# A change to a kernel

A Trainium2 kernel in Tile. Each change is traced through the code before it is run; then its result is given, and at the end why.

## The inputs

From the reference program:

~~~python
kernel_name = 'mk_gnn_resnorm_d4_gnn_r16_d47cf1'
~~~

The reference program's inputs, by name, type and shape:

~~~text
x: float32 [6250, 64]
src: int32 [106250]
dst: int32 [106250]
edge_type_16: int32 [106250]
edge_type_8: int32 [106250]
L0_gnn_weight: float32 [16, 64, 64]
L1_gnn_beta: float32 [1]
L2_gnn_W_l: float32 [64, 384]
L2_gnn_W_r: float32 [64, 384]
L2_gnn_att: float32 [6, 64]
L2_gnn_bias: float32 [64]
L3_gnn_W: float32 [2, 64, 64]
L3_gnn_coeff: float32 [8, 2]
L3_gnn_h_bias: float32 [64]
L3_gnn_loop_weight: float32 [64, 64]
~~~

## The kernel

This version passes the check below. Parts that the changes do not touch are left out, as marked.

~~~python
# ... lines 1 to 3 stand in the diff
import concourse.tile as tile
from concourse import mybir
from concourse.masks import make_identity
F32 = mybir.dt.float32
F16 = mybir.dt.float16
BF16 = mybir.dt.bfloat16
I32 = mybir.dt.int32
AF = mybir.ActivationFunctionType
OP = mybir.AluOpType
AX = mybir.AxisListType
PSUM = bass.MemoryType.PSUM
DRAM = bass.MemoryType.DRAM
N = 6250
E = 106250
D = 64
W = 125
NG = N // W
TJ = 18
EG = TJ * 128
RG = 7
RW = RG * TJ
NR = (NG + RG - 1) // RG
NT = NG * TJ
BS = 170
NB = E // BS
PAD = EG + 128
R0 = 16
R3 = 8
H = 6
BIG = 1e30
EPS = 1e-5
C1 = 130
SELU_S = 1.0507009873554804934193349852946
SELU_A = 1.6732632423543772848170429916717
LO = [0, 4, 10, 18, 24, 31, 38, 44, 51, 59, 66, 72, 80, 87, 94, 101, 108, 115]
HI = [11, 19, 28, 36, 44, 52, 61, 69, 76, 85, 92, 101, 109, 117, 124, 124, 124, 124]
WW = [(20, 24, 28, 32, 18)[j // 4] for j in range(TJ)]
WJ = [min(max((LO[j] + HI[j] + 1 - WW[j]) // 2, 0), W - WW[j]) for j in range(TJ)]
NQ = (TJ + 3) // 4
RUNS = [(0, 4, 0, 2), (4, 4, 22, 7), (8, 4, 49, 7), (12, 3, 79, 7), (15, 3, 93, 0)]
RJ = [w + d * t for _, n, w, d in RUNS for t in range(n)]
assert all(r <= w and w + n <= r + 32 and r + 32 <= W for r, w, n in zip(RJ, WJ, WW))
NBT = (NG + 3) // 4
NO = 6
TS = NBT + NO
# ... lines 49 to 54 stand in the diff
    p = np.arange(128)
    j = p % TJ
    c = np.zeros((128, 32), np.float32)
    c[:, 0] = 128 * j
    c[:, 1] = np.array(WJ)[j]
    c[:, 2] = (np.array(WJ) + np.array(WW))[j] - 1
    c[:, 5] = p
    for r in range(NR):
        c[:, 8 + r] = W * (RG * r + p // TJ)
    c[:NG, 16] = W * np.arange(NG)
    c[:, 3] = np.array(RJ)[j]
    c[64:, 4] = p[64:] % 32
    sel = np.zeros((W, TJ, 2, 64), np.float16)
    for t in range(TJ):
        for m in range(32):
            sel[RJ[t] + m, t, 0, m] = 1
            sel[RJ[t] + m, t, 1, 32 + m] = 1
    return {"c_col": c, "c_sel": sel}
def stage(inputs, small=False):
    f = {k: np.ascontiguousarray(np.asarray(v)) for k, v in inputs.items()}
    pad = np.zeros((PAD, 4), f["src"].dtype)
    pad[:, 1] = 1 << 20
    ed = np.stack([f["src"], f["dst"], f["edge_type_16"], f["edge_type_8"]], axis=1)
    a = {
        "x": f["x"],
        "edges": np.concatenate([ed, pad], axis=0),
        "dst": np.concatenate([f["dst"], pad[:512, 1]]),
# ... lines 82 to 103 left out
def bcast(ap, p):
    return bass.AP(tensor=ap.tensor, offset=ap.offset, ap=[[0, p]] + list(ap.ap))
def alloc(k):
    nc, i, cp = k.nc, k.i, k.cp
# ... lines 108 to 115 left out
    k.zero = cp.tile([1, 512], F16, name="zero")
    nc.vector.memset(k.zero, 0.0)
    k.sti = cp.tile([128, NR], I32, name="sti")
    k.idx = cp.tile([128, NT], I32, name="idx")
    k.rell = cp.tile([128, NG, 4 * NQ], F16, name="rell")
    nc.vector.memset(k.rell, -1.0)
# ... lines 122 to 129 left out
    k.slrow = k.dp.tile([NG, NBT * 128], F16, name="slrow")
    k.srrow = k.dp.tile([NG, SG], F16, name="srrow")
    k.relrow = k.dp.tile([NT, 128], F16, name="relrow")
    k.strow = k.dp.tile([NT, 128], BF16, name="strow")
# ... lines 134 to 141 left out
    k.tab1 = k.dp.tile([N, C1], F16, name="tab1")
    k.tab2 = k.dp.tile([N, 128], F16, name="tab2")
    k.tab3 = k.dp.tile([N, 128], F32, name="tab3")
def prologue(k):
    tc, nc, i = k.tc, k.nc, k.i
    c0 = k.c0
# ... lines 148 to 184 left out
    ad = k.dp.tile([NG], F32, name="ad")
# ... lines 186 to 198 left out
    st = c0.tile([128, NR], F32, name="st")
    nc.vector.tensor_scalar(st, a7, k.ccol[:, 0:1], float(E), op0=OP.add, op1=OP.min)
    nc.vector.tensor_scalar(st, st, 4.0, None, op0=OP.mult)
    nc.vector.tensor_copy(k.sti, st)
    k.key0 = c0.tile([128, NT], F32, name="key0")
def prep(k, r):
    nc, i, pp = k.nc, k.i, k.pp
    n = min(RW, NT - r * RW)
    t0 = r * RW
# ... lines 208 to 239 left out
    nc.sync.dma_start(k.relrow[t0:t0 + n], rw[:n])
    nc.sync.dma_start(k.strow[t0:t0 + n], sb[:n])
# ... lines 242 to 244 left out
    nc.vector.tensor_copy(k.idx[:, t0:t0 + n], pt[:, 0, :n])
    nc.vector.tensor_copy(k.rel[:, t0:t0 + n], pt[:, 1, :n])
    nc.vector.tensor_copy(k.key0[:, t0:t0 + n], pt[:, 2, :n])
    nc.vector.tensor_scalar(k.rell[:, r * RG:r * RG + n // TJ, :TJ],
# ... lines 249 to 257 left out
    nc.vector.tensor_scalar(v[:, 2, :n], k.rel[:, t0:t0 + n], 1.0, None, op0=OP.add)
    src, sg, tb = pt[:, 0, :n], f[:, 0, :n], f[:, 1, :n]
    nc.vector.tensor_scalar(sg, src, -(W - 1) / 2.0, 1.0 / W, op0=OP.add, op1=OP.mult)
    nc.vector.tensor_scalar(sg, sg, RND, -RND, op0=OP.add, op1=OP.add)
    nc.vector.tensor_copy(v[:, 0, :n], sg)
    nc.vector.scalar_tensor_tensor(v[:, 1, :n], sg, -float(W), src, op0=OP.mult, op1=OP.add)
# ... lines 264 to 267 left out
    nc.vector.tensor_scalar(c[:, 2, :n], k.rel[:, t0:t0 + n], 0.0, None, op0=OP.is_ge)
    nc.vector.scalar_tensor_tensor(c[:, 3, :n], sg, 1.0, c[:, 2, :n], op0=OP.add, op1=OP.mult)
def bucket(k, g):
    nc, wp = k.nc, k.bp
    r, t0 = divmod(g * TJ, RW)
    v = k.vals[r][:, :, t0:t0 + TJ]
    c = k.ecol[r][:, :, t0:t0 + TJ]
    ob = wp.tile([128, TJ, NG], F16, name="ob")
    nc.vector.tensor_tensor(ob, k.io[:, None, 1:NG + 1].to_broadcast([128, TJ, NG]),
                            c[:, 3, :, None].to_broadcast([128, TJ, NG]), op=OP.is_equal)
    C = [k.pc.tile([128, TJ // 2, NG], F32, name=f"C{h}", tag=f"c{h}") for h in range(2)]
    hj = TJ // 2
    for h in range(2):
        nc.tensor.matmul(C[h], k.tri, ob[:, h * hj:(h + 1) * hj], start=True, stop=False,
                         skip_group_check=True)
    for j in range(TJ - 1):
        for h in range(2):
            j0 = max(j + 1, h * hj)
            m = (h + 1) * hj - j0
            if m > 0:
                nc.tensor.matmul(C[h][:, j0 - h * hj:hj], k.one,
                                 ob[:, j:j + 1].to_broadcast([128, m, NG]), start=False,
                                 stop=False, skip_group_check=True)
# ... lines 291 to 317 left out
    nc.vector.scalar_tensor_tensor(to, to, float(NBT), c[:, 1], op0=OP.add, op1=OP.subtract)
# ... lines 319 to 324 left out
    nc.vector.tensor_tensor(ot, k.io[:, None, 1:TS + 1].to_broadcast([128, TJ, TS]),
                            ti[:, :, None].to_broadcast([128, TJ, TS]), op=OP.is_equal)
    yield
    ov4 = wp.tile([128, TJ, 4, TS], F16, name="ov4")
    for a in range(4):
        nc.vector.tensor_tensor(ov4[:, :, a], ot, v[:, a, :, None].to_broadcast([128, TJ, TS]),
# ... lines 331 to 333 left out
    for j in range(TJ):
        nc.scalar.activation(op[:, j], k.io[:, :128], AF.Abs, bias=pi[:, j:j + 1])
        if j % 6 == 5:
            nc.scalar.activation(op[:, j - 5:j + 1], op[:, j - 5:j + 1], AF.Relu, bias=1.0,
                                 scale=-1.0)
# ... lines 339 to 347 left out
    nc.vector.scalar_tensor_tensor(k.idx2[:, g], pl[:, 0, NBT:], float(W), pv[:, 0, NBT:],
# ... lines 349 to 355 left out
    nc.sync.dma_start(k.slrow[g].rearrange("(t p) -> t p", p=128), rw[:NBT])
    nc.sync.dma_start(k.srrow[g].rearrange("(t p) -> t p", p=128), rw[TS:])
    yield
def onehots(k, wp, rel, name, bufs=2):
    o = wp.tile([128, 5, W, 4], F16, name=name, bufs=bufs)
    k.nc.vector.tensor_tensor(
        o, k.io4[:, None].to_broadcast([128, 5, W, 4]),
        rel.rearrange("p (q t) -> p q t", t=4)[:, :, None, :].to_broadcast([128, 5, W, 4]),
        op=OP.is_equal)
    return o
def gather(k, g, table, cols, dt, tag):
    G = k.gp.tile([128, TJ, cols], dt, name=tag)
# ... lines 368 to 373 left out
def rsqrt(k, wp, out, v, eps):
# ... lines 375 to 378 left out
    nc.scalar.activation(c[:, 1:2], c[:, 1:2], AF.Exp, scale=-0.5)
# ... lines 380 to 391 left out
def layer0(k, g):
    nc, wp = k.nc, k.wp
    G0 = gather(k, g, k.i["x"], D, F32, "g0")
    for _ in range(10):
# ... lines 396 to 399 left out
    A = [k.pA.tile([128, 512], F32, name=f"A{b}", tag="a") for b in range(4)]
    for b in range(4):
        nc.tensor.matmul(A[b], k.zero[:, :128], k.zero, start=True, stop=False,
                         skip_group_check=True)
    for j in range(TJ):
# ... lines 405 to 409 left out
        b, o = divmod(w, 512)
        n0 = min(n, 512 - o)
        nc.tensor.matmul(A[b][:, o:o + n0], G[:, j].rearrange("p a d -> p (a d)"), oh[:, :n0],
                         start=False, stop=False, skip_group_check=True)
        if n0 < n:
            nc.tensor.matmul(A[b + 1][:, :n - n0], G[:, j].rearrange("p a d -> p (a d)"),
                             oh[:, n0:n], start=False, stop=False, skip_group_check=True)
# ... lines 417 to 419 left out
    for b in range(4):
        src = A[b].rearrange("p (d r) -> p r d", r=R0)
        nc.scalar.copy(S[:, :, 32 * b:32 * b + 32], src)
# ... lines 423 to 436 left out
    c = wp.tile([W, 4], F32, name="c1")
# ... lines 438 to 442 left out
    t = k.T1[:, g]
# ... lines 444 to 449 left out
def slot_loads(k, g, rows):
    nc, lp = k.nc, k.lp
    sl = lp.tile([W, NBT * 128], F16, name="sl")
# ... lines 453 to 463 left out
def layer1(k, g):
    nc, wp = k.nc, k.wp
    G = k.gp.tile([128, TS, C1], F16, name="g1")
    overflow(k, g, G[:, NBT:], k.tab1[:, :])
    sl, sr = slot_loads(k, g, True)
    for _ in range(3):
        yield
    os_ = wp.tile([W, NBT * 128], F16, name="os1")
    nc.vector.tensor_scalar(os_, sl, k.ccol[:W, 5:6], None, op0=OP.is_equal)
    x = k.xs[:, g, None, :].to_broadcast([W, 2, D])
# ... lines 474 to 486 left out
    for c0 in range(0, NBT, 3):
        c1 = min(NBT, c0 + 3)
        gp = k.pg.tile([128, 3, C1], F32, name="gps", tag="g")
        for t in range(c0, c1):
            for i in range(4):
                b = 4 * t + i
                o = gp[32 * i:32 * i + 32, t - c0]
                if b < NG:
                    nc.tensor.matmul(o, os_[:, 32 * b:32 * b + 32], k.T1[:, b], start=True,
                                     stop=True, skip_group_check=True)
                else:
                    nc.tensor.matmul(o, k.zero[:, :32], k.zero[:, :C1], start=True, stop=True,
                                     skip_group_check=True)
        nc.scalar.copy(G[:, c0:c1], gp[:, :c1 - c0])
        yield
    GT = wp.tile([128, TS, 128], F16, name="GT")
    for c0 in range(0, TS, 8):
        c1 = min(TS, c0 + 8)
        gp = k.pt.tile([128, 8, 128], F16, name="gpT", tag="t")
        for j in range(c0, c1):
            nc.tensor.transpose(gp[:, j - c0], G[:, j, 0:128], k.idh)
        if c0 == 8:
            nc.vector.tensor_copy(GT[:, c0:c1], gp[:, :c1 - c0])
        else:
            nc.scalar.copy(GT[:, c0:c1], gp[:, :c1 - c0])
# ... lines 512 to 537 left out
    nc.vector.tensor_mul(X, X, nr[:, :, None].to_broadcast([128, TS, D]))
    yield
    ag = k.pa.tile([W, D], F32, name="ag", tag="a")
    for c0 in range(0, TS, 4):
        c1 = min(TS, c0 + 4)
        pT = k.pT.tile([128, 4, 128], F32, name="pT", tag="p")
        for j in range(c0, c1):
            nc.tensor.transpose(pT[:, j - c0, :W], Pm[:, 128 * j:128 * j + 128], k.idf[:W, :W])
        ph = wp.tile([128, 4, W], F32, name="ph", bufs=3)
        nc.scalar.copy(ph[:, :c1 - c0], pT[:, :c1 - c0, :W])
        yield
        for j in range(c0, c1):
# ... lines 550 to 558 left out
    t = wp.tile([W, 128], F16, name="t2")
    nc.scalar.copy(t[:, 0:D], k.xs[:, g])
    nc.vector.tensor_sub(t[:, D:2 * D], k.xs[:, g], t[:, 0:D])
    nc.sync.dma_start(k.tab2[g * W:(g + 1) * W], t)
    yield
def setup2(k):
    nc, i, cp = k.nc, k.i, k.cp
    sel = k.pp.tile([W, TJ, 2, 64], F16, name="selh", bufs=1)
    nc.scalar.dma_start(sel, i["c_sel"])
    k.sel = cp.tile([W, TJ, 2, 64], BF16, name="sel")
    nc.vector.tensor_copy(k.sel, sel)
    wf = k.pp.tile([128, 3, H * D], F32, name="wf", bufs=1)
    nc.scalar.dma_start(wf[:, 0], i["wl"])
    nc.scalar.dma_start(wf[:, 1], i["wr"])
    ab = k.pp.tile([128, H * D], F32, name="ab", bufs=1)
    nc.scalar.dma_start(ab, bcast(i["att"], 128))
    nc.vector.tensor_add(wf[:, 2], wf[:, 0], wf[:, 1])
    k.WH = cp.tile([128, 3, 2, 440], F16, name="WH")
    nc.vector.memset(k.WH, 0.0)
    pr = k.pp.tile([128, H * D], F32, name="pr", bufs=1)
    v = k.pp.tile([128, 3, H], F32, name="v2s", bufs=1)
    for s in range(3):
        nc.scalar.copy(k.WH[:, s, 0, :H * D], wf[:, s])
        nc.vector.tensor_sub(k.WH[:, s, 1, :H * D], wf[:, s], k.WH[:, s, 0, :H * D])
        nc.vector.scalar_tensor_tensor(pr, wf[:, s], 0.2, ab, op0=OP.mult, op1=OP.mult)
        nc.vector.tensor_reduce(v[:, s], pr.rearrange("p (h f) -> p h f", h=H), axis=AX.X,
# ... lines 585 to 592 stand in the diff
    nc.vector.tensor_scalar(k.attc, k.attc, 0.8, None, op0=OP.mult)
    w3 = k.pp.tile([128, 3, D], F32, name="w3f", bufs=1)
    nc.scalar.dma_start(w3[:, 0:2], i["w3"])
    nc.scalar.dma_start(w3[:, 2], i["lw"])
    k.W3 = cp.tile([128, 2, 3 * D], F16, name="W3")
    w3 = w3.rearrange("p a d -> p (a d)")
    nc.vector.tensor_copy(k.W3[:, 0], w3)
    nc.vector.tensor_sub(k.W3[:, 1], w3, k.W3[:, 0])
    k.hb = cp.tile([W, D], F32, name="hb")
    nc.scalar.dma_start(k.hb, bcast(i["hb"], W))
    k.cof = cp.tile([128, 2 * R3], F32, name="cof")
    nc.scalar.dma_start(k.cof, bcast(i["coeff"], 128))
    k.b2 = cp.tile([W, D], F32, name="b2")
    nc.scalar.dma_start(k.b2, bcast(i["bias2"], W))
# ... lines 607 to 618 stand in the diff
class Blk:
    def __init__(self, k, s_, g, q):
        self.k, self.s_, self.g, self.q = k, s_, g, q
        self.js = list(range(4 * q, min(4 * q + 4, TJ)))
        self.n = 128 * len(self.js)
    def s1(self):
        k, s_, q, n, js = self.k, self.s_, self.q, self.n, self.js
        nc, wp, G = k.nc, k.wp, s_.G
        tp = k.pt.tile([128, 512], F16, name="tp", tag="t")
        for t, j in enumerate(js):
            nc.tensor.transpose(tp[:, 128 * t:128 * t + 128], G[:, j], k.idh)
        self.XT = XT = wp.tile([128, 512], F16, name="XT", bufs=3)
        nc.scalar.copy(XT[:, :n], tp[:, :n])
        nc.scalar.copy(s_.XO[:D, 512 * q:512 * q + n], tp[:D, :n])
        self.rs = []
    def s2(self, c):
        k, s_, n = self.k, self.s_, self.n
        nc, wp = k.nc, k.wp
        z = k.pz.tile([128, 512], F32, name="z", tag="z")
        nc.tensor.matmul(z[:, :n], k.WH[:, 0, 0, 128 * c:128 * c + 128], self.XT[:, :n],
                         start=True, stop=False, skip_group_check=True)
        for t, j in enumerate(self.js):
            nc.tensor.matmul(z[:, 128 * t:128 * t + 128], s_.GRW[:, j, 128 * c:128 * c + 128],
                             s_.XO[:, 128 * j:128 * j + 128], start=False,
                             stop=j == self.js[-1], skip_group_check=True)
        r = wp.tile([128, 512], F32, name="rs", bufs=6)
        nc.scalar.activation(r[:, :n], z[:, :n], AF.Relu)
        self.rs.append(r)
    def s3(self):
        k, s_ = self.k, self.s_
        for c in range(-2, 3):
            for t, j in enumerate(self.js):
                rows, o = quad(j)
                if c == -2:
                    lhs, rhs = k.WH[:, 0, 0, 384 + o:416 + o], self.XT[:, 128 * t:128 * t + 128]
                elif c == -1:
                    lhs, rhs = s_.GRW[:, j, 384 + o:416 + o], s_.XO[:, 128 * j:128 * j + 128]
                else:
# ... lines 657 to 673 stand in the diff
                          bass.AP(tensor=k.strow.tensor,
                                  offset=k.strow.offset + (g * TJ + q) * 128,
# ... lines 676 to 684 stand in the diff
    gw = wp.tile([W, 2, 440], F16, name="gw")
# ... lines 686 to 691 stand in the diff
        for s in range(2):
            nc.sync.dma_start(s_.GRW[D + 32 * s:D + 32 * s + 32, j:j + n],
                              bass.AP(tensor=grt.tensor, offset=grt.offset + w * 880 + s * 440,
# ... lines 695 to 701 stand in the diff
        for s in range(2):
# ... lines 703 to 709 stand in the diff
                         skip_group_check=True)
    for s in range(2):
        nc.tensor.matmul(es[96:128], k.WH[:, 2, s, 408:440], xw, start=s == 0, stop=s == 1,
# ... lines 713 to 733 stand in the diff
        spv = bass.AP(tensor=sp.tensor, offset=sp.offset + 6 * o,
                      ap=[list(sp.ap[0]), [6, s], [32, q], [1, H]])
        nc.vector.tensor_copy(MCv[:, o:o + s, :q, 0:H], spv)
        nc.vector.tensor_sub(MCv[:, o:o + s, :q, H:2 * H], spv, MCv[:, o:o + s, :q, 0:H])
    yield
# ... lines 739 to 749 stand in the diff
    nc.vector.tensor_add(m2, MS[:, :, 0:H], MS[:, :, H:2 * H])
    pb = wp.tile([W, 2], F32, name="pb")
    nc.vector.tensor_scalar(pb, MS[:, :, 12], -1.0, BIG, op0=OP.add, op1=OP.mult)
    nc.vector.tensor_add(m2, m2, pb[:, :, None].to_broadcast([W, 2, H]))
    m1 = wp.tile([W, H], F32, name="m1")
    nc.vector.tensor_max(m1, m2[:, 0], m2[:, 1])
    nc.vector.tensor_max(m1, m1, en[:, 0])
    nm = wp.tile([W, 2, H], BF16, name="nm")
    nc.vector.tensor_scalar(nm[:, 0], m1, -1.0, None, op0=OP.mult)
    nc.vector.scalar_tensor_tensor(nm[:, 1], m1, -1.0, nm[:, 0], op0=OP.mult, op1=OP.subtract)
    yield
    np_ = k.pt.tile([128, TJ, H], F32, name="np", tag="t")
    for j in range(TJ):
# ... lines 763 to 769 stand in the diff
    yield
    for j in range(TJ):
# ... lines 772 to 782 stand in the diff
        ppv = bass.AP(tensor=pp_.tensor, offset=pp_.offset + 6 * o,
                      ap=[list(pp_.ap[0]), [6, s], [32, q], [1, H]])
        nc.vector.tensor_scalar(pf[:, 4 * o:4 * o + s * q].rearrange("p (s q) h -> p s q h", q=q),
                                ppv, 3e4, None, op0=OP.min)
    ph = wp.tile([128, TJ, 12], F16, name="ph2")
    nc.vector.tensor_copy(ph[:, :, 0:H], pf[:, :TJ])
    nc.vector.tensor_sub(ph[:, :, H:12], pf[:, :TJ], ph[:, :, 0:H])
    yield
    ag = [k.pa.tile([128, 512], F32, name=f"ag{s}", tag="a") for s in range(2)]
    den = ag[1][:12, 256:384]
    for t in (ag[0], ag[1]):
        nc.tensor.matmul(t[:, :510], k.zero[:, :128], k.zero[:, :510], start=True, stop=False,
                         skip_group_check=True)
    for q in range(NQ):
        js = list(range(4 * q, min(4 * q + 4, TJ)))
        nt = len(js)
        n = WW[js[0]]
        oh = wp.tile([128, 4, 32, H], F16, name="oh6")
        for t, j in enumerate(js):
# ... lines 802 to 810 stand in the diff
                             stop=False, skip_group_check=True)
            for s in range(2):
                d0 = min(max(85 - w, 0), n)
                if d0:
                    nc.tensor.matmul(ag[0][:, 6 * w:6 * (w + d0)], G[:, j], po[s][:, t, :d0],
                                     start=False, stop=False, skip_group_check=True)
                if d0 < n:
                    nc.tensor.matmul(ag[1][:, 6 * (w + d0 - 85):6 * (w + n - 85)], G[:, j],
                                     po[s][:, t, d0:n], start=False, stop=False,
                                     skip_group_check=True)
        yield
    A = wp.tile([128, 2, H, W], F16, name="A2")
    for s, (d0, d1) in enumerate(((0, 85), (85, W))):
        src = ag[s][:, :6 * (d1 - d0)].rearrange("p (d h) -> p h d", h=H)
        nc.scalar.copy(A[:, 0, :, d0:d1], src)
        nc.vector.tensor_sub(A[:, 1, :, d0:d1], src, A[:, 0, :, d0:d1])
    ds_ = wp.tile([12, 128], F32, name="ds")
    nc.vector.tensor_copy(ds_, den)
# ... lines 829 to 834 stand in the diff
    nc.vector.scalar_tensor_tensor(dn[:, 0:H], dn[:, 0:H], 1e-16, dn[:, H:12], op0=OP.add,
                                   op1=OP.add)
# ... lines 837 to 843 stand in the diff
                         stop=s == 1)
    o = k.pt.tile([W, H, D], F32, name="o2", tag="t")
    for h in range(H):
        for n_, (s, s2) in enumerate(((0, 0), (0, 1), (1, 0), (1, 1))):
            nc.tensor.matmul(o[:, h], A[:, s, h], k.WH[:, 0, s2, D * h:D * h + D], start=n_ == 0,
                             stop=n_ == 3)
    yield
# ... lines 851 to 856 stand in the diff
    nc.vector.tensor_scalar(v[:, 1], v[:, 0], 0.0, None, op0=OP.min)
    nc.scalar.activation(v[:, 1], v[:, 1], AF.Exp)
# ... lines 859 to 864 stand in the diff
    yield
    x = k.xs[:, g]
    xh = wp.tile([W, 2, D], F16, name="xh3")
    nc.scalar.copy(xh[:, 0], x)
# ... lines 869 to 880 stand in the diff
    nc.vector.tensor_copy(k.Y[:, g, 0], y32)
# ... lines 882 to 923 stand in the diff
    with k.tc.tile_pool(name="cf", bufs=2) as p:
        for b in range(2):
            c = k.c2[:, b].rearrange("p g t -> p (g t)")
            for v in range(R3):
                co = k.cof[:, 2 * v + b:2 * v + b + 1]
                t = p.tile([128, NG * TS], F32, name="cft") if v else c
                nc.vector.tensor_scalar(t, et, float(v), co, op0=OP.is_equal, op1=OP.mult)
                if v:
                    nc.vector.tensor_add(c, c, t)
def layer3(k, g):
    nc, wp = k.nc, k.wp
    Go = k.gp.tile([128, NO, 128], F32, name="go")
    overflow(k, g, Go, k.tab3[:, :])
    sl = slot_loads(k, g, False)
    for _ in range(2):
        yield
    os_ = wp.tile([W, NBT * 128], F16, name="os1")
    nc.vector.tensor_scalar(os_, sl, k.ccol[:W, 5:6], None, op0=OP.is_equal)
    od = onehots(k, wp, k.rel2[:, g], "od")
    ms = wp.tile([128, TS, D], F32, name="ms")
    mh = wp.tile([128, TS, 2, D], F16, name="mh")
    A = k.pa.tile([W, 128], F32, name="A3", tag="a")
    yield
    for c0 in range(0, TS, 4):
        c1 = min(TS, c0 + 4)
        if c0 < NBT:
            gp = k.pg.tile([128, 4, 128], F32, name="g3p", tag="g")
        for t in range(c0, min(c1, NBT)):
            for i in range(4):
                b = 4 * t + i
                o = gp[32 * i:32 * i + 32, t - c0]
                if b < NG:
                    for h in range(2):
                        nc.tensor.matmul(o, os_[:, 32 * b:32 * b + 32], k.Y[:, b, h],
                                         start=h == 0, stop=h == 1, skip_group_check=True)
# ... lines 959 to 970 stand in the diff
        for t in range(c0, c1):
            nc.tensor.matmul(A, od[:, t // 4, :, t % 4], mh[:, t].rearrange("p a d -> p (a d)"), start=t == 0,
                             stop=t == TS - 1)
        yield
    y = wp.tile([W, D], F32, name="y")
    nc.vector.tensor_add(y, k.xs[:, g], A[:, 0:D])
    nc.vector.tensor_add(y, y, A[:, D:2 * D])
    yield
# ... lines 979 to 994 stand in the diff
    ne = (e + 127) // 128
    with ExitStack() as ctx:
        cp = ctx.enter_context(tc.tile_pool(name="gcp", bufs=1))
        wp = ctx.enter_context(tc.tile_pool(name="gwp", bufs=1))
        ps = ctx.enter_context(tc.tile_pool(name="gps", bufs=1, space=PSUM))
        dp = ctx.enter_context(tc.tile_pool(name="gdp", bufs=1, space=DRAM))
        tabs = [dp.tile([nd * 128, D + 2], F32, name=f"gtab{a}") for a in range(2)]
        io = cp.tile([128, 128], F32, name="gio")
        nc.gpsimd.iota(io, pattern=[[1, 128]], base=0, channel_multiplier=0,
                       allow_small_or_imprecise_dtypes=True)
        idf = cp.tile([128, 128], F32, name="gidf")
        make_identity(nc, idf)
        w0 = cp.tile([D, R0, D], F32, name="gw0")
        nc.sync.dma_start(w0.rearrange("p r o -> p (r o)"), i["w0"][0:D])
        wl = cp.tile([D, 2, H * D], F32, name="gwl")
        nc.sync.dma_start(wl[:, 0], i["wl"][0:D])
        nc.sync.dma_start(wl[:, 1], i["wr"][0:D])
        att = cp.tile([128, H * D], F32, name="gatt")
        nc.sync.dma_start(att, bcast(i["att"], 128))
        b2 = cp.tile([128, D], F32, name="gb2")
        nc.sync.dma_start(b2, bcast(i["bias2"], 128))
        w3 = cp.tile([D, 2, D], F32, name="gw3")
        nc.sync.dma_start(w3, i["w3"][0:D])
        cof = cp.tile([128, 2 * R3], F32, name="gcof")
        nc.sync.dma_start(cof, bcast(i["coeff"], 128))
        hb = cp.tile([128, D], F32, name="ghb")
# ... lines 1021 to 1096 left out
        def max_tile(heads, oh, at):
            ng = wp.tile([128, 128], F32, name="gng")
            nc.vector.tensor_scalar(ng, oh, -1.0, BIG, op0=OP.add, op1=OP.mult)
            for h in range(heads):
                m = wp.tile([128, 128], F32, name="gm")
                nc.vector.scalar_tensor_tensor(m, oh, at[:, h:h + 1], ng, op0=OP.mult, op1=OP.add)
# ... lines 1103 to 1137 left out
        def sum0(tab, dv):
            nc.vector.memset(acc, 0.0)
            with tc.For_i(0, ne * 128, 128) as ev:
                ef, xs, oh, _ = edge(tab, ev, False)
# ... lines 1142 to 1150 left out
        def sum3(tab, dv):
            nc.vector.memset(acc, 0.0)
            with tc.For_i(0, ne * 128, 128) as ev:
                ef, xs, oh, _ = edge(tab, ev, False)
# ... lines 1155 to 1183 left out
        def update2(x, y):
# ... lines 1185 to 1196 left out
            nc.vector.scalar_tensor_tensor(v[:, 0], v[:, 0], 1.0 / H, b2, op0=OP.mult, op1=OP.add)
# ... lines 1198 to 1213 left out
        for L in range(4):
            src, dst = tabs[L % 2], tabs[1 - L % 2]
            nc.vector.memset(base, 0.0)
            with tc.For_i(0, nd * 128, 128) as dv:
                (sum0, sum1, sum2, sum3)[L](src, dv)
                xr = wp.tile([128, D + 2], F32, name="gxr")
                nc.sync.dma_start(xr, src[bass.ds(dv, 128)])
# ... lines 1221 to 1231 left out
def flag(k):
    nc = k.nc
    with k.tc.tile_pool(name="fl", bufs=1) as p, \
            k.tc.tile_pool(name="flps", bufs=1, space=PSUM) as ps:
# ... lines 1236 to 1247 left out
        nc.vector.tensor_reduce(c[:, 2:3], k.cnt, axis=AX.X, op=OP.add)
        nc.vector.tensor_reduce(c[:, 3:4], k.lost[:, :k.ng], axis=AX.X, op=OP.add)
        ch = p.tile([128, 4], F16, name="fch")
        nc.vector.tensor_copy(ch, c)
        ones = p.tile([128, 1], F16, name="fo")
        nc.vector.memset(ones, 1.0)
        s = ps.tile([1, 4], F32, name="fs")
        nc.tensor.matmul(s, ones, ch, start=True, stop=True)
        f = p.tile([1, 4], F32, name="ff")
        nc.vector.tensor_copy(f, s)
        nc.vector.tensor_add(f[:, 3:4], f[:, 3:4], f[:, 0:1])
        nc.vector.tensor_add(f[:, 3:4], f[:, 3:4], f[:, 1:2])
        nc.vector.tensor_scalar(f[:, 2:3], f[:, 2:3], float(E), None, op0=OP.not_equal)
        nc.vector.tensor_add(f[:, 3:4], f[:, 3:4], f[:, 2:3])
        nc.vector.tensor_scalar(k.flag, f[:, 3:4], 1.0, None, op0=OP.min)
def run0(k, ng):
    tc = k.tc
    with tc.tile_pool(name="c0", bufs=1) as k.c0, \
            tc.tile_pool(name="ps0", bufs=2, space=PSUM) as k.ps, \
            tc.tile_pool(name="pA0", bufs=4, space=PSUM) as k.pA, \
            tc.tile_pool(name="pc0", bufs=1, space=PSUM) as k.pc, \
            tc.tile_pool(name="pp", bufs=2) as k.pp, tc.tile_pool(name="bp0", bufs=2) as k.bp, \
            tc.tile_pool(name="gp0", bufs=3) as k.gp, tc.tile_pool(name="wp0", bufs=2) as k.wp:
        prologue(k)
        for _ in prep(k, 0):
            pass
        def group(g):
# ... lines 1275 to 1285 stand in the diff
    with tc.tile_pool(name="gp1", bufs=3) as k.gp, tc.tile_pool(name="lp1", bufs=2) as k.lp, \
            tc.tile_pool(name="wp1", bufs=2) as k.wp, \
            tc.tile_pool(name="pg1", bufs=2, space=PSUM) as k.pg, \
            tc.tile_pool(name="pt1", bufs=1, space=PSUM) as k.pt, \
# ... lines 1290 to 1296 stand in the diff
        setup2(k)
    coeffs(k)
    with tc.tile_pool(name="gp2", bufs=4) as k.gp, tc.tile_pool(name="wp2", bufs=2) as k.wp, \
            tc.tile_pool(name="pz2", bufs=2, space=PSUM) as k.pz, \
# ... lines 1301 to 1314 stand in the diff
    with tc.tile_pool(name="cp", bufs=1) as k.cp, tc.tile_pool(name="dp", bufs=1, space=DRAM) as k.dp:
        nc.scalar.preload_act_table_set("natural_log_exp_and_others")
        alloc(k)
        with tc.tile_pool(name="t1", bufs=1) as tp:
            k.T1 = tp.tile([W, NG, C1], F16, name="T1")
            run0(k, ng)
            flag(k)
            if layers > 1:
                run1(k, ng)
        if layers > 2:
            with tc.tile_pool(name="y3", bufs=1) as tp:
                k.Y = tp.tile([W, NG, 2, 128], F16, name="Y")
                k.c2 = tp.tile([128, 2, NG, TS], F32, name="c2")
                run2(k, ng)
                if layers > 3:
                    run3(k, ng)
        if "dbg" in o:
            k.nc.sync.dma_start(o["dbg"].rearrange("(g p) d -> p g d", p=W)[:, :ng], k.xs[:, :ng])
        if "cnt" in o:
            k.nc.sync.dma_start(o["cnt"], k.cnt)
def body(tc, i, o, ng=NG, layers=4):
    k = K()
    k.tc, k.nc, k.i, k.o = tc, tc.nc, i, o
    with tc.tile_pool(name="flagp", bufs=1) as fp:
        k.flag = fp.tile([1, 1], I32, name="flag")
        fast(k, ng, layers)
        if layers == 4:
# ... lines 1342 to 1344 left out
def kernel(**inputs):
    import concourse.bacc as bacc
    from concourse.bass_utils import run_bass_kernel_spmd
# ... lines 1348 to 1356 left out
~~~

## The check

Each version is built for the chip and then run in the instruction-level simulator with its race detector on. The run must end, and the outputs must be finite and agree with the reference within bounds. A version can fail by a data race, a semaphore race, a deadlock, NaN or inf, wrong values, a read of memory that it has not written, or a refusal by the build. The simulator fills memory that was never written with NaN and refuses most reads of bytes that still belong to an earlier tile. Tile gives a tile its slot at its first write; tiles of one tag take their slots in the order in which the code first writes them, while other ready work may be reordered; a deadlock over slots is found when the kernel is built. The race detector takes semaphore waits and drains, with what follows from them, as order. Queue order serves between TensorE's matmuls and transposes, except in the row-tile case below; on another engine it does not order a compute instruction's write after an earlier compute instruction's read, whatever the distance. It also counts as data races, when nothing orders them, two engines on one PSUM bank and 32-partition quadrant, reads included; two matmuls from different row tiles of one tiling mode into one bank and quadrant; and two Pool instructions in which different Q7 cores both read or both write the same 16 partitions, the cores being counted from each operand's start partition. A wait on an engine's compute instruction covers its earlier compute instructions. Most reads of SBUF or PSUM bytes last written under another tensor's name are refused, padding included.

## Change 1, to the kernel above

~~~diff
--- before.py
+++ after.py
@@ -1,3 +1,4 @@
+import heapq
 import numpy as np
 from contextlib import ExitStack
 import concourse.bass as bass
@@ -49,6 +50,12 @@
 SG = TS * 128
 CAP = 32
 RND = 12582912.0
+P1, T1 = 14, None
+P3, T3 = 6, None
+ACT0 = (1, 3)
+P2 = 20
+T2 = [[3, 8, 11, 15, 19], [20, 24, 28, 32, 36], [24 + 4 * (i // 3) + i % 3 for i in range(15)],
+      [31, 35, 39, 43, 47], [48 + i for i in range(60)]]
 class K:
     pass
 def consts_np():
@@ -585,8 +592,10 @@
                                 op=OP.add)
         nc.vector.tensor_copy(k.WH[:, s, 0, H * D + 24:H * D + 24 + H], v[:, s])
         nc.vector.tensor_sub(k.WH[:, s, 1, H * D + 24:H * D + 24 + H], v[:, s], k.WH[:, s, 0, H * D + 24:H * D + 24 + H])
-    k.GRW = [cp.tile([128, TJ, 440], F16, name=f"GRW{b}") for b in range(2)]
-    for t in k.GRW:
+    k.rot = {}
+    k.held = set()
+    k.rot["GRW"] = [cp.tile([128, TJ, 440], F16, name=f"GRW{b}") for b in range(2)]
+    for t in k.rot["GRW"]:
         nc.vector.tensor_copy(t[:D], k.WH[:D, 0, 1, None, :].to_broadcast([D, TJ, 440]))
     k.attc = cp.tile([128, 3, 56], F32, name="attc")
     nc.scalar.dma_start(k.attc, i["attc"])
@@ -607,12 +616,12 @@
     k.io6 = cp.tile([128, W, H], F16, name="io6")
     nc.gpsimd.iota(k.io6, pattern=[[1, W], [0, H]], base=0, channel_multiplier=0,
                    allow_small_or_imprecise_dtypes=True)
-    k.MC = [cp.tile([128, 4 * NQ, 13], BF16, name=f"MC{b}") for b in range(2)]
-    for t in k.MC:
+    k.rot["MC"] = [cp.tile([128, 4 * NQ, 13], BF16, name=f"MC{b}") for b in range(2)]
+    for t in k.rot["MC"]:
         nc.vector.memset(t, 1.0)
-    k.NM = [cp.tile([128, TJ, 56], BF16, name=f"NM{b}") for b in range(2)]
-    k.SB = [cp.tile([128, 128], BF16, name=f"SB{b}") for b in range(3)]
-    for t in k.NM + k.SB:
+    k.rot["NM"] = [cp.tile([128, TJ, 56], BF16, name=f"NM{b}") for b in range(2)]
+    k.rot["SB"] = [cp.tile([128, 128], BF16, name=f"SB{b}") for b in range(3)]
+    for t in k.rot["NM"] + k.rot["SB"]:
         nc.vector.memset(t, 0.0)
 def quad(j):
     return slice(32 * (j % 4), 32 * (j % 4) + 32), 24 - 6 * (j // 4)
@@ -657,17 +666,22 @@
                     lhs, rhs = k.attc[:, c, o:o + 32], self.rs[c][:, 128 * t:128 * t + 128]
                 k.nc.tensor.matmul(s_.eT[rows], lhs, rhs, start=False, stop=False,
                                    skip_group_check=True)
-def layer2_start(k, g):
+def take(k, g, name):
+    b = g % len(k.rot[name])
+    assert (name, b) not in k.held
+    k.held.add((name, b))
+    return k.rot[name][b]
+def release(k, g, name):
+    k.held.remove((name, g % len(k.rot[name])))
+def layer2_start(k, g, s_):
     nc, wp = k.nc, k.wp
-    s_ = K()
     s_.G = gather(k, g, k.tab2[:, :], 128, F16, "g2")
     own = wp.tile([W, 128], F16, name="own")
     nc.sync.dma_start(own, k.tab2[g * W:(g + 1) * W])
     relb = wp.tile([128, EG], F16, name="relb", bufs=1)
     nc.sync.dma_start(relb[D:], bcast(k.relrow[g * TJ:(g + 1) * TJ].rearrange("t e -> (t e)"), D))
     s_.XO = wp.tile([128, EG], F16, name="XO", bufs=3)
-    s_.GRW = k.GRW[g % 2]
-    s_.SB = k.SB[g % 3]
+    s_.SB = take(k, g, "SB")
     for q in range(4):
         ns = (TJ - q + 3) // 4
         nc.sync.dma_start(s_.SB[32 * q:32 * q + 6 * ns],
@@ -676,9 +690,9 @@
                                   ap=[[512, ns], [0, H], [1, 128]]))
     xp = k.pt.tile([128, 128], F16, name="xp", tag="t")
     nc.tensor.transpose(xp[:, :W], own, k.idh[:W, :W])
-    s_.xw = xw = wp.tile([128, W], F16, name="xw", bufs=3)
+    s_.xw = xw = wp.tile([128, W], F16, name="xw", bufs=4)
     nc.scalar.copy(xw, xp[:, :W])
-    yield s_
+    yield
     gp = k.pt.tile([W, 440], F32, name="grp", tag="t")
     for s in range(2):
         nc.tensor.matmul(gp, xw, k.WH[:, 1, s], start=s == 0, stop=s == 1)
@@ -686,6 +700,7 @@
     nc.scalar.copy(gw[:, 0], gp)
     nc.vector.tensor_sub(gw[:, 1], gp, gw[:, 0])
     grt = k.grt[g % 2]
+    s_.GRW = take(k, g, "GRW")
     nc.sync.dma_start(grt, gw)
     j = 0
     for _, n, w, d in RUNS:
@@ -695,7 +710,7 @@
                                       ap=[[880, 32], [880 * d, n], [1, 440]]))
         j += n
     nc.vector.tensor_scalar(s_.XO[D:], relb[D:], k.ccol[D:, 4:5], None, op0=OP.is_equal)
-    yield s_
+    yield
     rz = []
     for c in range(3):
         zs = k.pz.tile([128, W], F32, name="zs", tag="z")
@@ -703,7 +718,7 @@
             nc.tensor.matmul(zs, k.WH[:, 2, s, 128 * c:128 * c + 128], xw, start=s == 0, stop=s == 1)
         rz.append(wp.tile([128, W], F32, name=f"rz{c}"))
         nc.scalar.activation(rz[c], zs, AF.Relu)
-    yield s_
+    yield
     es = k.pt.tile([128, W], F32, name="es", tag="t")
     for c in range(3):
         nc.tensor.matmul(es[32 * c:32 * c + 32], k.attc[:, c, 24:56], rz[c], start=True, stop=True,
@@ -713,21 +728,24 @@
                          skip_group_check=True)
     ess = wp.tile([128, W], F32, name="ess")
     nc.scalar.copy(ess, es)
-    yield s_
+    yield
     ep = k.pt.tile([W, 128], F32, name="ep", tag="t")
     nc.tensor.transpose(ep, ess, k.idf)
-    s_.en = wp.tile([W, 2, H], F32, name="en", bufs=3)
+    s_.en = wp.tile([W, 2, H], F32, name="en", bufs=4)
     nc.vector.tensor_reduce(s_.en[:, 0], ep.rearrange("p (c h) -> p h c", c=4)[:, 0:H], axis=AX.X,
                             op=OP.add)
-    yield s_
 def layer2_end(k, g, s_):
     nc, wp = k.nc, k.wp
     G, XO, eT, en, xw = s_.G, s_.XO, s_.eT, s_.en, s_.xw
+    ol = onehots(k, wp, k.rell[:, g], "ol", 1)
+    yield
     SC = wp.tile([128, 128], F32, name="SC")
     nc.vector.tensor_tensor_scan(SC, s_.SB, eT, -BIG, OP.add, OP.max)
+    release(k, g, "SB")
     sp = k.pt.tile([128, 128], F32, name="sp", tag="t")
     nc.tensor.transpose(sp, SC, k.idf)
-    MC = k.MC[g % 2]
+    yield
+    MC = take(k, g, "MC")
     MCv = MC.rearrange("p (s q) h -> p s q h", q=4)
     for s, q in ((4, 4), (1, 2)):
         o = 0 if s == 4 else 4
@@ -739,11 +757,11 @@
     MP = k.pt.tile([W, 2, 13], F32, name="MP", tag="t")
     nc.tensor.matmul(MP, k.zero[:, :W], k.zero[:, :26], start=True, stop=False,
                      skip_group_check=True)
-    ol = onehots(k, wp, k.rell[:, g], "ol", 1)
-    yield
     for j in range(TJ):
         nc.tensor.matmul(MP[:, j % 2], ol[:, j // 4, :, j % 4], MC[:, j], start=False, stop=False,
                          skip_group_check=True)
+    release(k, g, "MC")
+    yield
     MS = wp.tile([W, 2, 13], F32, name="MS")
     nc.vector.tensor_copy(MS, MP)
     m2 = wp.tile([W, 2, H], F32, name="m2")
@@ -763,7 +781,8 @@
         for s in range(2):
             nc.tensor.matmul(np_[D:, j], k.sel[:, j, s], nm[:, s], start=s == 0, stop=s == 1,
                              skip_group_check=True)
-    NM = k.NM[g % 2]
+    yield
+    NM = take(k, g, "NM")
     nc.vector.tensor_copy(NM[D:, :, 24:30], np_[D:])
     nc.vector.tensor_sub(en[:, 1], en[:, 0], m1)
     nc.scalar.activation(en[:, 1], en[:, 1], AF.Exp)
@@ -772,11 +791,13 @@
         rows, o = quad(j)
         nc.tensor.matmul(eT[rows], NM[D:, j, o:o + 32], XO[D:, 128 * j:128 * j + 128], start=False,
                          stop=j >= TJ - 4, skip_group_check=True)
+    release(k, g, "NM")
     PT = wp.tile([128, 128], F32, name="PT")
     nc.scalar.activation(PT, eT, AF.Exp)
     yield
     pp_ = k.pt.tile([128, 128], F32, name="pp2", tag="t")
     nc.tensor.transpose(pp_, PT, k.idf)
+    yield
     pf = wp.tile([128, 4 * NQ, H], F32, name="pf")
     for s, q in ((4, 4), (1, 2)):
         o = 0 if s == 4 else 4
@@ -802,9 +823,11 @@
             nc.vector.tensor_scalar(oh[:, t, :n], k.io6[:, WJ[j]:WJ[j] + n],
                                     k.rel[:, g * TJ + j:g * TJ + j + 1], None, op0=OP.is_equal)
         po = [wp.tile([128, 4, 32, H], F16, name=f"po{s}") for s in range(2)]
+        yield
         for s in range(2):
             pv = ph[:, js[0]:js[0] + nt, None, H * s:H * s + H].to_broadcast([128, nt, n, H])
             nc.vector.tensor_tensor(po[s][:, :nt, :n], oh[:, :nt, :n], pv, op=OP.mult)
+        yield
         for t, j in enumerate(js):
             w = WJ[j]
             nc.tensor.matmul(den[:, w:w + n], ph[:, j], oh[:, t, :n, 0], start=False,
@@ -829,6 +852,7 @@
     yield
     dp = k.pt.tile([128, 12], F32, name="dp", tag="t")
     nc.tensor.transpose(dp, ds_, k.idf[:12, :12])
+    yield
     dn = wp.tile([W, 12], F32, name="dn")
     nc.vector.tensor_copy(dn, dp[:W])
     nc.vector.tensor_add(dn[:, 0:H], dn[:, 0:H], en[:, 1])
@@ -837,7 +861,6 @@
     nc.vector.reciprocal(dn[:, H:12], dn[:, 0:H])
     nc.vector.tensor_scalar(dn[:, 0:H], dn[:, H:12], 1.0 / H, None, op0=OP.mult)
     nc.vector.tensor_mul(dn[:, H:12], dn[:, 0:H], en[:, 1])
-    yield
     gs = k.pt.tile([W, H, D], F32, name="gs", tag="t")
     for s in range(2):
         nc.tensor.matmul(gs.rearrange("p h f -> p (h f)"), xw, k.WH[:, 0, s, :H * D], start=s == 0,
@@ -851,6 +874,7 @@
     ox = wp.tile([W, 2 * H, D], F32, name="ox", bufs=1)
     nc.vector.tensor_mul(ox[:, H:], gs, dn[:, H:12, None].to_broadcast([W, H, D]))
     nc.vector.tensor_mul(ox[:, 0:H], o, dn[:, 0:H, None].to_broadcast([W, H, D]))
+    yield
     v = wp.tile([W, 4, D], F32, name="v2v")
     nc.vector.tensor_reduce(v[:, 0], ox.rearrange("p h f -> p f h"), axis=AX.X, op=OP.add)
     nc.vector.tensor_add(v[:, 0], v[:, 0], k.b2)
@@ -859,6 +883,7 @@
     nc.vector.tensor_scalar(v[:, 2], v[:, 0], 0.0, SELU_S, op0=OP.max, op1=OP.mult)
     nc.vector.tensor_scalar(v[:, 1], v[:, 1], -1.0, SELU_S * SELU_A, op0=OP.add, op1=OP.mult)
     nc.vector.tensor_add(v[:, 3], v[:, 1], v[:, 2])
+    yield
     y = wp.tile([W, D], F32, name="y")
     nc.vector.tensor_add(y, v[:, 3], k.xs[:, g])
     ln(k, wp, y, k.xs[:, g])
@@ -869,12 +894,14 @@
     nc.vector.tensor_sub(xh[:, 1], x, xh[:, 0])
     tp = k.pt.tile([128, 128], F16, name="tp3", tag="t")
     nc.tensor.transpose(tp[:, :W], xh.rearrange("p a d -> p (a d)"), k.idh[:W, :W])
+    yield
     xT = wp.tile([128, W], F16, name="xT3")
     nc.scalar.copy(xT, tp[:, :W])
     yield
     yp = k.pt.tile([W, 3 * D], F32, name="yp3", tag="t")
     for s in range(2):
         nc.tensor.matmul(yp, xT, k.W3[:, s], start=s == 0, stop=s == 1)
+    yield
     y32 = wp.tile([W, 128], F32, name="y32")
     nc.scalar.copy(y32, yp[:, 0:128])
     nc.vector.tensor_add(k.xs[:, g], x, yp[:, 128:192])
@@ -882,42 +909,29 @@
     nc.vector.tensor_sub(k.Y[:, g, 1], y32, k.Y[:, g, 0])
     nc.vector.tensor_add(k.xs[:, g], k.xs[:, g], k.hb)
     nc.sync.dma_start(k.tab3[g * W:(g + 1) * W], y32)
-def layer2(k, ng):
-    k.grt = [k.dp.tile([W, 2, 440], F16, name=f"grt{a}") for a in range(2)]
-    eq = {}
-    b1 = b2 = None
-    ends = []
-    def end():
-        if ends and next(ends[0], 0) == 0:
-            ends.pop(0)
-    start = layer2_start(k, 0)
-    for _ in range(NQ):
-        st = next(start)
-    for u in range(ng * NQ + 2):
-        g, q = divmod(u, NQ)
-        if q == 0 and g < ng:
-            cur = st
-            start = layer2_start(k, g + 1) if g + 1 < ng else None
-            cur.eT = k.pe.tile([128, 128], F32, name="eT", tag="e")
-            k.nc.tensor.matmul(cur.eT, k.zero[:, :128], k.zero[:, :128], start=True, stop=False,
-                               skip_group_check=True)
-        b0 = Blk(k, cur, g, q) if g < ng else None
-        if b0:
-            b0.s1()
-        for c in range(3):
-            if b1:
-                b1.s2(c)
-            end()
-        if b2:
-            b2.s3()
-            if b2.q == NQ - 1:
-                ends.append(layer2_end(k, b2.g, b2.s_))
-        if start and g < ng:
-            st = next(start)
-        b1, b2 = b0, b1
-        end()
-    while ends:
-        end()
+def layer2(k, g):
+    s_ = K()
+    blocks = []
+    def step1():
+        for q in range(NQ):
+            blocks.append(Blk(k, s_, g, q))
+            blocks[q].s1()
+            yield
+    def step2():
+        for q in range(NQ):
+            for c in range(3):
+                blocks[q].s2(c)
+                yield
+    def step3():
+        s_.eT = k.pe.tile([128, 128], F32, name="eT", tag="e")
+        k.nc.tensor.matmul(s_.eT, k.zero[:, :128], k.zero[:, :128], start=True, stop=False,
+                           skip_group_check=True)
+        for q in range(NQ):
+            blocks[q].s3()
+            if q < NQ - 1:
+                yield
+        release(k, g, "GRW")
+    return [layer2_start(k, g, s_), step1(), step2(), step3(), layer2_end(k, g, s_)]
 def coeffs(k):
     nc = k.nc
     et = k.et2.rearrange("p g t -> p (g t)")
@@ -959,12 +973,23 @@
                 else:
                     nc.tensor.matmul(o, k.zero[:, :32], k.zero[:, :128], start=True, stop=True,
                                      skip_group_check=True)
-        for t in range(c0, c1):
-            src = gp[:, t - c0] if t < NBT else Go[:, t - NBT]
-            tm = wp.tile([128, D], F32, name="tm3", bufs=4)
-            nc.scalar.activation(tm, src[:, 0:D], AF.Copy, scale=k.c2[:, 0, g, t:t + 1])
-            nc.vector.scalar_tensor_tensor(ms[:, t], src[:, D:2 * D], k.c2[:, 1, g, t:t + 1], tm,
-                                           op0=OP.mult, op1=OP.add)
+        n = c1 - c0
+        t0 = wp.tile([128, 4, D], F32, name="tm0")
+        t1 = wp.tile([128, 4, D], F32, name="tm1")
+        for a, b in ((c0, min(c1, NBT)), (max(c0, NBT), c1)):
+            if a < b:
+                src = gp[:, a - c0:b - c0] if a < NBT else Go[:, a - NBT:b - NBT]
+                for t in range(a, b):
+                    nc.scalar.activation(t1[:, t - c0], src[:, t - a, D:2 * D], AF.Copy,
+                                         scale=k.c2[:, 1, g, t:t + 1])
+                    if c0 // 4 in ACT0:
+                        nc.scalar.activation(t0[:, t - c0], src[:, t - a, 0:D], AF.Copy,
+                                             scale=k.c2[:, 0, g, t:t + 1])
+                if c0 // 4 not in ACT0:
+                    nc.vector.tensor_mul(t0[:, a - c0:b - c0], src[:, :, 0:D],
+                                         k.c2[:, 0, g, a:b, None].to_broadcast([128, b - a, D]))
+        yield
+        nc.vector.tensor_add(ms[:, c0:c1], t0[:, :n], t1[:, :n])
         yield
         nc.scalar.copy(mh[:, c0:c1, 0], ms[:, c0:c1])
         nc.vector.tensor_sub(mh[:, c0:c1, 1], ms[:, c0:c1], mh[:, c0:c1, 0])
@@ -979,16 +1004,23 @@
     ln(k, wp, y, k.xs[:, g])
     nc.sync.dma_start(k.o["y"][g * W:(g + 1) * W], k.xs[:, g])
     yield
-def pipeline(n, make, period):
-    gens, g, tick = [], 0, 0
-    while g < n or gens:
-        if tick % period == 0 and g < n:
-            gens.append(make(g))
+def pipeline(n, make, period, ticks=None):
+    heap = []
+    def put(g, th, gen, p):
+        t = p
+        if ticks:
+            t = ticks[th][min(p, len(ticks[th]) - 1)]
+        heapq.heappush(heap, (g * period + t, g, th, p, gen))
+    g = 0
+    tick = 0
+    while heap or g < n:
+        while g < n and (not heap or heap[0][0] >= g * period):
+            for th, gen in enumerate(make(g)):
+                put(g, th, gen, 0)
             g += 1
-        for gen in list(gens):
-            if next(gen, 0) == 0:
-                gens.remove(gen)
-        tick += 1
+        _, gg, th, p, gen = heapq.heappop(heap)
+        if next(gen, 0) != 0:
+            put(gg, th, gen, p + 1)
 def general(k, n, e):
     tc, nc, i = k.tc, k.nc, k.i
     nd = (n + 127) // 128
@@ -1275,11 +1307,7 @@
             gens = [layer0(k, g), bucket(k, g)]
             if g % RG == 2 and g // RG + 1 < NR:
                 gens.append(prep(k, g // RG + 1))
-            while gens:
-                for gen in list(gens):
-                    if next(gen, 0) == 0:
-                        gens.remove(gen)
-                yield
+            return gens
         pipeline(ng, group, 10)
 def run1(k, ng):
     tc = k.tc
@@ -1290,7 +1318,7 @@
             tc.tile_pool(name="pS1", bufs=2, space=PSUM) as k.pS, \
             tc.tile_pool(name="pT1", bufs=2, space=PSUM) as k.pT, \
             tc.tile_pool(name="pa1", bufs=1, space=PSUM) as k.pa:
-        pipeline(ng, lambda g: layer1(k, g), 14)
+        pipeline(ng, lambda g: [layer1(k, g)], P1, T1)
 def run2(k, ng):
     tc = k.tc
     with tc.tile_pool(name="pp2", bufs=1) as k.pp:
@@ -1301,14 +1329,15 @@
             tc.tile_pool(name="pt2", bufs=2, space=PSUM) as k.pt, \
             tc.tile_pool(name="pe2", bufs=2, space=PSUM) as k.pe, \
             tc.tile_pool(name="pa2", bufs=2, space=PSUM) as k.pa:
-        layer2(k, ng)
+        k.grt = [k.dp.tile([W, 2, 440], F16, name=f"grt{a}") for a in range(2)]
+        pipeline(ng, lambda g: layer2(k, g), P2, T2)
 def run3(k, ng):
     tc = k.tc
     with tc.tile_pool(name="gp3", bufs=3) as k.gp, tc.tile_pool(name="lp3", bufs=2) as k.lp, \
             tc.tile_pool(name="wp3", bufs=2) as k.wp, \
             tc.tile_pool(name="pg3", bufs=3, space=PSUM) as k.pg, \
             tc.tile_pool(name="pa3", bufs=2, space=PSUM) as k.pa:
-        pipeline(ng, lambda g: layer3(k, g), 6)
+        pipeline(ng, lambda g: [layer3(k, g)], P3, T3)
 def fast(k, ng, layers):
     tc, nc, o = k.tc, k.nc, k.o
     k.ng, k.vals, k.ecol = ng, {}, {}
~~~

### Trace

1. Hunks in order.
- Import, constants `P1..T2`: schedule tables only; `ACT0`: the `layer3` trips whose `t0` is written by ScalarE.
- `setup2`: `GRW`, `MC`, `NM`, `SB` move into `k.rot`; same shapes.
- `take`/`release`: build-time asserts on slot `g % len`.
- `layer2_start`: five steps; `xw`, `en` get 4 bufs; `GRW` taken in step 1.
- `layer2_end`: `ol` (bufs 1) moves first; yields added and moved around tiles of PSUM tag "t".
- `layer2`: five generators per group; `eT` (tag "e") zeroed in `step3`.
- `layer3`: `tm0`, `tm1` replace `tm3`; ScalarE and VectorE both read `gp` (tag "g").
- `pipeline`: heap ordered by `(g*period+t, g, th, p)`.
- `run0`..`run3`: lists of generators; `k.grt` allocated in `run2`.

2. `pipeline` without ticks. Step p runs at time `g*period+p`, older group first, as the old tick loop did. `put` is called with `p + 1` while `next` returns None. The old `group` ran its generators in list order per tick, which `th` reproduces. `prep` has no new lines. Layers 0 and 1 trace in their former order, apart from the wrapper's final empty tick.

3. Layer 2 times, offset 20g. Start steps: 3, 8, 11, 15, 19. `s1`: 20, 24, 28, 32, 36. `s2`: 24, 25, 26, 28, 29, 30, up to 40, 41, 42. `s3`: 31, 35, 39, 43, 47. End: 48 upward. Does each name exist before use? `s2` of q=0 at 24 follows `s1` at 20; q=1 at 28 follows 24; q=4 at 40 follows 36. `s3` q=0 at 31 follows `rs` at 26; q=4 at 47 follows 42. `eT` is made at 31 and `en` at 19, both read from 48. Exhausted generators are resumed at the clamped last tick and only stop.

4. The asserts in `take`.
- `GRW`, 2 slots: taken at 20g+8, released at 20g+47 (q=4 has no yield, so `release` runs in that step). Group g+2 takes at 20g+48. One tick spare.
- `SB`, 3 slots: taken 20g+3, released 20g+49, retaken 20g+63.
- `MC`: taken at end step 2, released two steps later; `NM` spans two steps; both far inside 40.
No assert fires. Trace order puts `s3` reads of `GRW` before the next DMA into it, and Tile draws that write-after-read edge.

5. SBUF rotation in layer 2. `rs` has 6 bufs: block q writes three at 24+4q.., read at 31+4q. At time 30 six are live; the seventh (time 32) follows the read of q=0 at 31. Across groups: g has q=3 at 36-38 and q=4 at 40-42; `s3` q=3 reads at 43; group g+1 writes at 44. Six suffice. `XT`, 3 bufs: written 20+4q, last read 31+4q, fourth write at 32+4q. `XO`, 3 bufs: written from 8, next-but-two write at 68; last read is the `NM` matmul step, about end step 8, time 56. `G`, 4 bufs: 3 to 83; the `ag` loop starts near 60 with three yields for each of five q, ending near 75. `xw` 4 bufs: 3 to 83, last read at `gs`, near 78. These near counts rest on omitted lines but leave margin. `eT`, 2 bufs: 31 to about 57, reuse at 71.

6. PSUM tag "t", 2 bufs, with tiles held across a yield. `sp` is written at 49 and read at 50. End steps of two groups overlap (20 apart), and `tp`, `xp`, `grp`, `es`, `ep` are written and read inside one step. Could a third tile wait on a reader queued behind it? At the `gs`/`o` step both slots are held over a yield; any other "t" tile traced in that gap waits for `tensor_mul(ox...)` on VectorE. That is a deadlock only if that `tensor_mul` in turn depends, by data, slot or tag order, on the tile that waits; Tile may reorder other ready work, and exact ticks depend on omitted yields. It stays a possible build deadlock, not shown.

7. Layer 3 indices. NBT=13, TS=19, c0 = 0, 4, 8, 12, 16.
- c0=0: pairs (0,4), (13,4); only the first runs, `src = gp[:, 0:4]`.
- c0=12: (12,13) from `gp[:, 0:1]`, (13,16) from `Go[:, 0:3]`.
- c0=16: (16,13) skipped, (16,19) from `Go[:, 3:6]`, n=3.
All of `t0[:, :n]` and `t1[:, :n]` is written before `tensor_add`. The sum equals the old `src[D:2D]*c2[1] + src[0:D]*c2[0]`. For t=12, b=48..51, the quadrants with b≥50 are filled by the zero matmul, so `gp[:, 0]` is fully written. `tensor_mul` takes one PSUM input and one SBUF input, writes SBUF: legal.

8. Two engines on `gp`. The tile is 4×128 fp32, 2048 bytes, exactly one bank, all four quadrants. For c0//4 = 0 and 2, ScalarE issues four `activation(t1[:, t - c0], src[:, t - a, D:2 * D], ...)` and VectorE then issues `tensor_mul(t0[:, a - c0:b - c0], src[:, :, 0:D], ...)`. The Trainium skill, PSUM — Partial Sum Buffer, states that a ScalarE read and a VectorE read on one bank and quadrant collide even at disjoint columns. In the old code `tm` passed from the activation to the `scalar_tensor_tensor`, which ordered that pair; the data edge is gone, since `t0` and `t1` are separate tiles. What orders them now? Tile's bank tracking serializes any same-bank pair of two engines within one tensor, and both reads are of the tensor `gp`. The old loop already needed this: activation t+1 against the vector read of t had no data edge. The closing fact is the same-tensor serialization, so `tensor_mul` waits on the last activation. For c0//4 = 1 and 3 only ScalarE touches `gp`; c0=16 reads SBUF.

9. `tm0`, `tm1`, 2 bufs, held over one yield. A group writes them every 3 or 4 ticks, groups are 6 apart, so two or three groups sit in the loop together. Each tile lives from tick x to x+1, older group first. With loop period 3, groups 6 apart write on the same tick; five trips span 15 ticks, so three groups can overlap and three tiles be live. The third write then waits for the oldest group's `tensor_add`, traced later on VectorE. That add depends only on its own activations and, where c0//4 is not in `ACT0`, its own `tensor_mul`, which are traced before it; a `tensor_mul` waiting for a slot is not scheduled until one is released. The yields inside the loop are partly unprinted. `A` has 2 bufs in `pa3`, which already throttles a third group. Possible, not certain.

10. Moved `ol`, bufs 1: written at 48, read about 51, next write 68. `MP` is zeroed and accumulated in one step now, in its own bank. The zero matmul on `eT` directly precedes `s3`, full 128 partitions, `start=True`. The `NM[D:]` matmuls are a different row tile into `eT`, each waiting on the VectorE copy that follows later TensorE results.

11. Weighing. No fault is certain. A slot deadlock (steps 6, 9) ranks first among the possible ones, then a bank race. The riskiest new access is `tensor_mul` reading `gp` beside the ScalarE reads; both address the one tile `g3p`, which Tile serializes by bank. The `take` assert margins hold. The version is expected to pass.

Verdict before the run: it passes the check (chance of passing: 66 in 100).

### Result

The version passed the check.

## Why change 1 passed

A near version deadlocked:

~~~text
DeadlockException: Deadlock detected!
Tile ol_29693 (needed by I-29694, InstTensorTensor from kernel.py::368) is waiting for a slot of tag 'ol' (without tag= or offset=, a tile's tag is its name) of pool 'wp2' (bufs=1); all of that tag's slots are held by ol_29030.
Tile xw_28950 (needed by I-28951, InstTensorCopy from kernel.py::694) is waiting for a slot of tag 'xw' (without tag= or offset=, a tile's tag is its name) of pool 'wp2' (bufs=3); all of that tag's slots are held by xw_27968, xw_28089, xw_28436.
[cut]
~~~

From that version to this one:

~~~diff
--- before.py
+++ after.py
@@ -691,5 +691,5 @@
     xp = k.pt.tile([128, 128], F16, name="xp", tag="t")
     nc.tensor.transpose(xp[:, :W], own, k.idh[:W, :W])
-    s_.xw = xw = wp.tile([128, W], F16, name="xw", bufs=3)
+    s_.xw = xw = wp.tile([128, W], F16, name="xw", bufs=4)
     nc.scalar.copy(xw, xp[:, :W])
     yield
@@ -732,5 +732,5 @@
     ep = k.pt.tile([W, 128], F32, name="ep", tag="t")
     nc.tensor.transpose(ep, ess, k.idf)
-    s_.en = wp.tile([W, 2, H], F32, name="en", bufs=3)
+    s_.en = wp.tile([W, 2, H], F32, name="en", bufs=4)
     nc.vector.tensor_reduce(s_.en[:, 0], ep.rearrange("p (c h) -> p h c", c=4)[:, 0:H], axis=AX.X,
                             op=OP.add)
~~~

The change stretches a group's `layer2_end` over more ticks while a new group still starts every `P2 = 20`, so tiles carried from `layer2_start` to the end live longer. `xw` is written at tick 20g+3 (`T2[0][0]`) and last read by `nc.tensor.matmul(gs.rearrange(...), xw, ...)`. `layer2_end` starts at 48 and advances one tick per yield. The printed yields number 10 before the `ag` loop, 3 × `NQ` = 15 inside it and 2 after it, so that matmul is traced at 48+27 = 75; every line of `layer2_end` is printed.

With `bufs=3`, group g+3 writes `xw` at 63, while g, g+1 and g+2 hold all three slots. The near version's message states this: `xw_28950` waits for tag 'xw', held by three tiles. The deciding rule comes from the message and the code: a first write waits for a released slot when all of the tag's slots are held, and release follows the tile's last access, for `xw` its last read. The wait closes into a cycle through tag "t": `grp` of group g+3, traced at 68, is written by a matmul that reads the stalled `xw`, and `gs` of group g, whose matmul would free the slot, is a later tile of the same tag and so is first written after `grp`. `bufs=4` moves the reuse to 83, after 75.

`en` is written at 19 and last read in the `gs` step, 75; three slots give reuse at 79, so its fourth slot is likely margin, and the printed message does not name it (not run alone). `ol` has `bufs=1` in both versions; its wait is likely downstream of the `xw` stall. The deadlock arises at build, so no program results.

On a chip. No chip run of this version is shown, and a pass in the simulator leaves that open.

The trace in hindsight. Step 5 decided it: `xw` with 4 slots is reused at 83, after its last read. Its ticks were estimates, and "These near counts rest on omitted lines" is false: all yields of `layer2_end` are printed, which also makes step 6's "omitted yields" false. "Ending near 75": the printed yields put the loop's last matmuls at 58+14 = 72. "`gs`, near 78": the printed count is 75. The `ag` loop starts at 58, not near 60, and the `NM` matmul step, the last read of `XO` and `eT`, is end step 7, time 55. Step 4 has `MC` "released two steps later"; it is taken in end step 2 and released in end step 3. Step 9's "partly unprinted" is false: the loop of `layer3` has three printed yields per trip. Step 10, "`MP` is zeroed and accumulated in one step now", rests on a yield placement the hunk supports. Step 11 ranked a slot deadlock first but placed it in steps 6 and 9, and named the `gp` read as the riskiest new access; the near version shows the tight place was the `xw` slot count, which step 5 never tested at 3 (reuse at 63). The result settles steps 6 and 9: no slot deadlock on tag "t", `tm0` or `tm1`, and no bank race reported on `gp`.

To carry over. When yields are added or a software pipeline is retimed, count for each tile carried across stages, if its tag has one tile per period, the tick of its first write and last read; where write tick + `bufs` × period falls before the last read, a later first write is traced before the read that frees its slot, so check that its wait cannot close into a cycle.
